# A change to a kernel

A Trainium2 kernel in raw Bass. Each change is traced through the code before it is run; then its result is given, and at the end why.

## The inputs

From the reference program:

~~~python
kernel_name = 'mk_gnn_preln_d2_gnn_r64_dba9a5'
~~~

The reference program's inputs, by name, type and shape:

~~~text
x: float32 [100000, 16]
src: int32 [50000]
dst: int32 [50000]
edge_attr_16: float32 [50000, 16]
edge_attr_8: float32 [50000, 8]
L0_gnn_W1: float32 [8, 64]
L0_gnn_b1: float32 [64]
L0_gnn_W2: float32 [64, 256]
L0_gnn_b2: float32 [256]
L0_gnn_root: float32 [16, 16]
L0_gnn_bias: float32 [16]
L0_gnn_ln_w: float32 [16]
L0_gnn_ln_b: float32 [16]
L1_gnn_W_msg: float32 [16, 256]
L1_gnn_b_msg: float32 [256]
L1_gnn_W_attn: float32 [16, 256]
L1_gnn_b_attn: float32 [256]
~~~

## The kernel

This version passes the check below. Parts that the changes do not touch are left out, as marked.

~~~python
from contextlib import ExitStack
import concourse.bass as bass
from concourse import mybir
F32 = mybir.dt.float32
I32 = mybir.dt.int32
BF16 = mybir.dt.bfloat16
ALU = mybir.AluOpType
ACT = mybir.ActivationFunctionType
X = mybir.AxisListType.X
N = 100000
E = 50000
C = 16
P = 125
T = E // P
CT = 8
CE = CT * P
NCH = T // CT
NP = N // P
NS = NP // NCH
W = C * C
HID = 64
K8 = 8
ENDS = 2 * T
EP = 100
EG = ENDS // EP
SPLITC = E // 8 // (NCH // 2)
NB = 10
NN = NP // NB
EPS = 1e-5
SKIP = float(1 << 20)
BIG = 3.0e38
LINKS1 = 52
STEPS = NCH * 4
class Chain:
    def __init__(self, sem):
        self.sem, self.count, self.loop = sem, 0, None
    def next(self):
        self.count += 1
        if self.loop is None:
            return self.count
        i, first, per = self.loop
        return i * per + (self.count - first * per)
    def enter(self, i, first, per):
        self.loop = (i, first, per)
        self.start = self.count
    def leave(self, times):
        per = self.loop[2]
        assert self.count - self.start == per, (self.count, self.start, per)
        self.count = self.start + times * per
        self.loop = None
def gnn_kernel(nc, x, src_cols, dst, dst_cols, ends, end_cols, ea16T, ea8T, W1, b1, W2, b2, root, bias, ln_w, ln_b,
               Wm, bm, Wa, ba, ident, fold, out, part=2):
    agg_tab = nc.dram_tensor("agg_tab", [N, C + 1], F32, kind="Internal").ap()
    ft_tab = nc.dram_tensor("ft_tab", [N, C], F32, kind="Internal").ap()
    x1_tab = nc.dram_tensor("x1_tab", [N, C], F32, kind="Internal").ap()
    stack_tab = nc.dram_tensor("stack_tab", [6 * C, E], BF16, kind="Internal").ap()
    flag_tab = nc.dram_tensor("flag_tab", [E], F32, kind="Internal").ap()
    row_tab = nc.dram_tensor("row_tab", [4, T, 2, W], F32, kind="Internal").ap()
    with ExitStack() as ctx:
        def sb(name, shape, dt=F32):
            return ctx.enter_context(nc.sbuf_tensor(name, shape, dt))
        def sem(name):
            return ctx.enter_context(nc.semaphore(name))
        def sem2(name):
            return [sem(f"{name}_even"), sem(f"{name}_odd")]
        hb = sb("hb", [P, NP * C])
        ident_sb = sb("ident_sb", [128, 128])
        fold_sb = sb("fold_sb", [128, C])
# ... lines 69 to 73 left out
        ones_row = sb("ones_row", [1, P])
        lnw_sb = sb("lnw_sb", [P, C])
        lnb_sb = sb("lnb_sb", [P, C])
        wf_sb = sb("wf_sb", [C + 1, 2 * W])
# ... lines 78 to 86 left out
        ARENA = 27400
        arena = sb("arena", [128, ARENA])
        place = [0]
        def carve(rows, cols, dt=F32):
            words = cols if dt != BF16 else cols // 2
            a = arena[0:rows, place[0]:place[0] + words]
            place[0] += words
            assert place[0] <= ARENA, place[0]
            return a if dt == F32 else a.bitcast(dt)
        rr = carve(P, NP * C)
        base = place[0]
        xin = [carve(P, (CT + NS) * C).rearrange("p (t c) -> p t c", c=C) for _ in range(2)]
# ... lines 99 to 111 left out
        hT = carve(128, 2 * P).rearrange("p (g e) -> p g e", g=2)
        spx = carve(128, SPLITC)
        spr = carve(128, SPLITC)
        spb = carve(128, 3 * SPLITC, BF16).rearrange("p (k n) -> p k n", k=3)
        end_seg = carve(EP, EG * (C + 1)).rearrange("p (g c) -> p g c", g=EG)
        cen = carve(128, C)
        top0 = place[0]
        place[0] = 0
        d_i = carve(P, T, I32)
        d_next = carve(P, T, I32)
        d_first = carve(P, T, I32)
        d_last = carve(P, T, I32)
        c1, c2, c3, c4 = (carve(P, T) for _ in range(4))
        dn = carve(100, 500, I32)
        dq = carve(100, 500)
        e_b = carve(128, ENDS, I32)
        e_c = carve(EP, EG, I32)
        e_n = carve(EP, EG, I32)
        e_1 = carve(EP, EG)
        e_2 = carve(EP, EG)
        assert place[0] <= base
        place[0] = top0
        zero = carve(P, NP * (C + 1) // 8)
        place[0] = base
        ag = [carve(P, NN * (C + 1)).rearrange("p (n c) -> p n c", n=NN) for _ in range(2)]
        xn = [carve(P, NN * C).rearrange("p (n c) -> p n c", n=NN) for _ in range(2)]
        nt = carve(P, NN * C).rearrange("p (n c) -> p n c", n=NN)
        nq = carve(P, NN * C).rearrange("p (n c) -> p n c", n=NN)
        nz = [carve(P, NN * C).rearrange("p (n c) -> p n c", n=NN) for _ in range(2)]
        ns = [carve(P, NN * C).rearrange("p (n c) -> p n c", n=NN) for _ in range(1)]
        nst = carve(P, 6 * NN).rearrange("p (k n) -> p k n", k=6)
        place[0] = 0
        src1 = [carve(P, CT, I32) for _ in range(2)]
        rows1 = [carve(P, CT * C).rearrange("p (t c) -> p t c", c=C) for _ in range(2)]
        h1 = [carve(P, CT * C).rearrange("p (t c) -> p t c", c=C) for _ in range(2)]
        sq1 = carve(P, CT * C).rearrange("p (t c) -> p t c", c=C)
        st1 = carve(P, 4 * CT).rearrange("p (k t) -> p k t", k=4)
        stk = [carve(6 * C + 3, CE, BF16) for _ in range(2)]
        flg = [carve(128, CE) for _ in range(2)]
        dsb = [carve(P, CE, I32) for _ in range(2)]
        dc1 = [carve(P, 2 * CT).rearrange("p (k t) -> p k t", k=2) for _ in range(2)]
        sc1 = [carve(P, CT, I32) for _ in range(2)]
        base1 = place[0]
        Sm = [carve(P, CT * P).rearrange("p (t e) -> p t e", t=CT) for _ in range(2)]
        Lm = [carve(P, CT * P).rearrange("p (t e) -> p t e", t=CT) for _ in range(2)]
        En = [carve(P, 4 * W).rearrange("p (t m w) -> p t m w", t=2, m=2) for _ in range(8)]
        Mx = [carve(128, 4 * P).rearrange("p (h e) -> p h e", h=2) for _ in range(2)]
        MT = [carve(P, 2 * W).rearrange("p (t w) -> p t w", t=2) for _ in range(2)]
        dd = [carve(P, 2 * W).rearrange("p (t w) -> p t w", t=2) for _ in range(2)]
        ex = [carve(P, 2 * W).rearrange("p (t w) -> p t w", t=2) for _ in range(2)]
        lnd = [carve(P, 2 * W).rearrange("p (t w) -> p t w", t=2) for _ in range(2)]
        Rd = [carve(P, 2 * W).rearrange("p (t w) -> p t w", t=2) for _ in range(2)]
        at = carve(P, 2 * W).rearrange("p (t w) -> p t w", t=2)
        wv = [carve(P, 2 * W).rearrange("p (t w) -> p t w", t=2) for _ in range(2)]
        arow = [carve(2, 2 * W) for _ in range(2)]
        vr = [carve(P, 2 * C).rearrange("p (t c) -> p t c", t=2) for _ in range(2)]
# ... lines 168 to 178 left out
        place[0] = base1
        fin = [carve(P, NN * C) for _ in range(3)]
        bank = [ctx.enter_context(nc.psum_tensor(f"bank{i}", [128, 512], F32)) for i in range(8)]
        s_const = sem("s_const")
# ... lines 183 to 198 left out
        s_wf = sem("s_wf")
        l0_x = sem2("l0_x")
        l0_in = sem2("l0_in")
        l0_got = sem2("l0_got")
        l0_z = sem("l0_z")
        l0_h = sem("l0_h")
        l0_w = sem("l0_w")
        l0_prod = sem("l0_prod")
        l0_hx = sem("l0_hx")
        l0_ht = sem("l0_ht")
        l0_htc = sem("l0_htc")
        l0_root = sem("l0_root")
        l0_rootc = sem("l0_rootc")
        l0_msg = sem("l0_msg")
        l0_seg = sem("l0_seg")
        l0_segc = sem("l0_segc")
        l0_sc = sem("l0_sc")
        l0_put = sem2("l0_put")
        l0_gate = sem("l0_gate")
        sp_in = sem("sp_in")
        sp_done = sem("sp_done")
        sp_out = sem("sp_out")
        l0_run = sem("l0_run")
        l0_runT = sem("l0_runT")
        l0_runc = sem("l0_runc")
        l0_end = sem("l0_end")
        n_in = sem2("n_in")
        n_sq = sem("n_sq")
        n_sqd = sem("n_sqd")
        n_z = sem("n_z")
        n_silu = sem("n_silu")
        n_x1 = sem("n_x1")
        n_out = sem("n_out")
        l1_in = sem2("l1_in")
        l1_got = sem2("l1_got")
        l1_gate = sem("l1_gate")
        l1_sp = sem("l1_sp")
        l1_ones = sem("l1_ones")
        l1_pre = sem("l1_pre")
        l1_A = sem("l1_A")
        l1_e = sem("l1_e")
        l1_T = sem("l1_T")
        l1_M = sem("l1_M")
        l1_MT = sem("l1_MT")
        l1_MTc = sem("l1_MTc")
        l1_B = sem("l1_B")
        l1_d = sem("l1_d")
        l1_ex = sem("l1_ex")
        l1_D = sem("l1_D")
        l1_ln = sem("l1_ln")
        l1_R = sem("l1_R")
        l1_w = sem("l1_w")
        l1_F = sem("l1_F")
        l1_idx = sem2("l1_idx")
        l1_sc = sem("l1_sc")
        l1_S = sem("l1_S")
        l1_L = sem("l1_L")
        l1_ac = sem("l1_ac")
        l1_rowd = sem2("l1_rowd")
        l1_rowl = sem2("l1_rowl")
        l1_rowa = sem2("l1_rowa")
        b_in = sem("b_in")
        b_row = sem("b_row")
        b_T = sem("b_T")
        b_Tc = sem("b_Tc")
        l1_Fc = sem("l1_Fc")
        l1_put = sem2("l1_put")
        b_d = sem("b_d")
        b_x = sem("b_x")
# ... lines 268 to 274 left out
        def wait_pos(eng, s, value):
            if not (isinstance(value, int) and value <= 0):
                eng.wait_ge(s, value)
        def valid(i, k):
            return not isinstance(i, int) or 0 <= 8 * i + k < STEPS
        def run_slots(eng, slot, chain=None, links=0):
            turns = STEPS // 8
            for k in range(16):
# ... lines 283 to 294 left out
        def both(a):
            return a.rearrange("p (t w) -> p t w", t=2)
        block = ctx.enter_context(nc.Block())
        def bcast_rows(ap, rows, cols):
            return ap.rearrange("(a n) -> a n", a=1).broadcast_to([rows, cols])
        x_part = x.rearrange("(p n) c -> p (n c)", p=P)
        @block.sync
        def _(sp):
            def load(i, b):
# ... lines 304 to 307 left out
                sp.dma_start(xin[b][:, CT:, :].rearrange("p t c -> p (t c)"),
                             x_part[:, bass.ds(c * NS * C, NS * C)]).then_inc(l0_x[b], 16)
                if not (isinstance(i, int) and i == 0):
                    sp.wait_ge(l0_msg, c - 1)
# ... lines 312 to 318 left out
                                 ).then_inc(sp_in, 16)
            load(0, 0)
            for dst_ap, src_ap in (
                (d_i, dst_cols), (d_first, bcast_rows(dst_cols[0, :], P, T)),
                (d_last, bcast_rows(dst_cols[P - 1, :], P, T)), (dn, dst.rearrange("(p n) -> p n", p=100)),
                (e_b, bcast_rows(ends[0:ENDS], 128, ENDS)), (e_c, end_cols[0:EP, :]),
                (e_n, end_cols[EP:2 * EP, :]),
            ):
                sp.dma_start(dst_ap, src_ap).then_inc(s_dload, 16)
            sp.wait_ge(s_pad, 1)
            sp.dma_start(d_next[0:P - 1, :], dst_cols[1:P, :]).then_inc(s_dload, 16)
            for dst_ap, src_ap in (
                (w1_sb[:, :], W1), (b1_sb[:, :], b1.rearrange("(h a) -> h a", a=1)), (w2_sb[0:HID, :], W2),
                (w2_sb[HID:HID + 1, :], b2.rearrange("(a n) -> a n", a=1)), (lnb_sb[:, :], bcast_rows(ln_b, P, C)),
                (ident_sb[:, :], ident),
            ):
                sp.dma_start(dst_ap, src_ap).then_inc(s_const, 16)
            load(0, 1)
            with sp.Fori(1, NCH // 2) as i:
                load(i, 0)
                load(i, 1)
            sp.wait_ge(l0_put[0], 128 * (NCH // 2))
            sp.wait_ge(l0_put[1], 128 * (NCH // 2))
            sp.wait_ge(l0_end, 16 * EG)
            sp.wait_ge(l0_rootc, NCH)
            sp.wait_ge(sp_out, 96 * (NCH // 2))
            for k in range(NB):
                if k >= 2:
                    sp.wait_ge(n_x1, k - 1)
                sp.dma_start(ag[k % 2].rearrange("p n c -> p (n c)"),
                             agg_tab.rearrange("(p n) c -> p (n c)", p=P)[:, k * NN * (C + 1):(k + 1) * NN * (C + 1)]
                             ).then_inc(n_in[k % 2], 16)
                sp.dma_start(xn[k % 2].rearrange("p n c -> p (n c)"), x_part[:, k * NN * C:(k + 1) * NN * C]
                             ).then_inc(n_in[k % 2], 16)
            if part == 1:
                return
            sp.wait_ge(n_x1, NB)
            sp.wait_ge(n_out, 16 * NB)
            def load1(i, k):
                c, b = 2 * i + k // 4, (k % 8) // 4
                wait_pos(sp, l1_A, 8 * (c - 1))
                sp.sem_inc(l1_sp, 1)
                wait_pos(sp, l1_M, 4 * (c - 1))
                sp.sem_inc(l1_sp, 1)
                sp.dma_start(stk[b][0:6 * C, :], stack_tab[:, bass.ds(c * CE, CE)]).then_inc(l1_in[b], 16)
                sp.dma_start(flg[b], bcast_rows(flag_tab[bass.ds(c * CE, CE)], 128, CE)).then_inc(l1_in[b], 16)
                sp.dma_start(dsb[b], bcast_rows(dst[bass.ds(c * CE, CE)], P, CE)).then_inc(l1_in[b], 16)
            def load_idx(i, k):
                c, b = 2 * i + k // 4, (k % 8) // 4
                wait_pos(sp, l1_pre, c - 1)
                sp.sem_inc(l1_sp, 1)
                sp.dma_start(src1[b], src_cols[:, bass.ds(c * CT, CT)]).then_inc(l1_idx[b], 16)
            def rows_of(m, i, k):
                return row_tab[m, bass.ds(16 * i + 2 * k, 2), :, :].rearrange("t q w -> q t w")
            def slot(i, k):
                if k % 4 == 1 and valid(i, k + 3):
                    load1(i, k + 3)
                if k % 4 == 2 and valid(i, k + 6):
                    load_idx(i, k + 6)
                if valid(i, k - 3):
# ... lines 379 to 407 left out
            sp.wait_ge(b_put, 16 * EG)
            for k in range(NB + 2):
                if k < NB:
                    if k >= 3:
                        sp.wait_ge(f_out[k % 3], 16 * (k // 3))
                    sp.dma_start(fin[k % 3], ft_tab.rearrange("(p n) c -> p (n c)", p=P)[:, k * NN * C:(k + 1) * NN * C]
                                 ).then_inc(f_in[k % 3], 16)
                if k >= 2:
                    j = k - 2
                    sp.wait_ge(f_sum, j + 1)
                    sp.dma_start(out.rearrange("(p n) c -> p (n c)", p=P)[:, j * NN * C:(j + 1) * NN * C], fin[j % 3]
                                 ).then_inc(f_out[j % 3], 16)
            for k in range(3):
                sp.wait_ge(f_out[k], 16 * len(range(k, NB, 3)))
        @block.gpsimd
        def _(pool):
            pool.memset(root_sb[:, :], 0.0).then_inc(s_root0, 1)
            pool.memset(zero, 0.0).then_inc(s_zero, 1)
            def gather(i, b):
                pool.wait_ge(l0_x[b], 32 * (i + 1))
                pool.sem_inc(l0_gate, 1)
                for t in range(CT):
                    pool.indirect_dma_start(out=xin[b][:, t, :], out_offset=None, in_=x,
                                            in_offset=bass.IndirectOffsetOnAxis(ap=src0[b][:, t:t + 1], axis=0)
                                            ).then_inc(l0_got[b], 16)
            def scatter(i, b):
                pool.wait_ge(s_zeroed, 128)
                pool.wait_ge(l0_segc, 2 * i + b + 1)
                pool.wait_ge(l0_sc, 2 * i + b + 1)
                pool.sem_inc(l0_gate, 1)
                for t in range(CT):
                    pool.indirect_dma_start(out=agg_tab, out_offset=bass.IndirectOffsetOnAxis(ap=sc0[b][:, t:t + 1], axis=0),
                                            in_=segs[b][:, t, :], in_offset=None,
                                            bounds_check=N - 1, oob_is_err=False).then_inc(l0_put[b], 16)
            gather(0, 0)
            gather(0, 1)
            with pool.Fori(1, NCH // 2) as i:
                gather(i, 0)
                scatter(i - 1, 0)
                gather(i, 1)
                scatter(i - 1, 1)
            scatter(NCH // 2 - 1, 0)
            scatter(NCH // 2 - 1, 1)
            pool.wait_ge(l0_runc, 1)
            for g in range(EG):
                pool.indirect_dma_start(out=agg_tab, out_offset=bass.IndirectOffsetOnAxis(ap=idx_e[:, g:g + 1], axis=0),
                                        in_=end_seg[:, g, :], in_offset=None,
                                        bounds_check=N - 1, oob_is_err=False).then_inc(l0_end, 16)
            for k in range(NB):
                pool.wait_ge(n_silu, k + 1)
                pool.wait_ge(n_in[k % 2], 32 * (k // 2 + 1))
                pool.tensor_tensor(hb[:, k * NN * C:(k + 1) * NN * C], ns[0].rearrange("p n c -> p (n c)"),
                                   xn[k % 2].rearrange("p n c -> p (n c)"), ALU.add).then_inc(n_x1, 1)
            if part == 1:
                return
            pool.wait_ge(s_zeroed_ft, 128)
            pool.wait_ge(n_out, 16 * NB)
            def gather1(i, d):
                b = d % 2
                pool.wait_ge(l1_idx[b], 16 * (i + d // 2 + 1))
                wait_pos(pool, l1_pre, 2 * i + d - 1)
                pool.sem_inc(l1_gate, 1)
                for t in range(CT):
                    pool.indirect_dma_start(out=rows1[b][:, t, :], out_offset=None, in_=x1_tab,
                                            in_offset=bass.IndirectOffsetOnAxis(ap=src1[b][:, t:t + 1], axis=0)
                                            ).then_inc(l1_got[b], 16)
            def scatter1(i, d):
                b = d % 2
                pool.wait_ge(l1_Fc, 2 * i + d + 1)
                pool.wait_ge(l1_sc, 2 * i + d + 1)
                pool.sem_inc(l1_gate, 1)
                for t in range(CT):
                    pool.indirect_dma_start(out=ft_tab, out_offset=bass.IndirectOffsetOnAxis(ap=sc1[b][:, t:t + 1], axis=0),
                                            in_=fts[b][:, t, :], in_offset=None,
                                            bounds_check=N - 1, oob_is_err=False).then_inc(l1_put[b], 16)
            for c in range(3):
                gather1(0, c)
            with pool.Fori(1, NCH // 2 - 1) as i:
                gather1(i, 1)
                scatter1(i, -2)
# ... lines 488 to 490 left out
            for c in range(NCH - 4, NCH):
                scatter1(0, c)
            pool.wait_ge(b_fc, 1)
            for g in range(EG):
                pool.indirect_dma_start(out=ft_tab, out_offset=bass.IndirectOffsetOnAxis(ap=idx_e[:, g:g + 1], axis=0),
                                        in_=end_ft[:, g, :], in_offset=None,
                                        bounds_check=N - 1, oob_is_err=False).then_inc(b_put, 16)
        @block.tensor
# ... lines 499 to 501 left out
            def weights(i, b, s):
                c = 2 * i + b
                if not (isinstance(i, int) and i == 0 and b == 0 and s < 2):
                    pe.wait_ge(l0_prod, 4 * c + s - 1)
                for k in range(2):
                    t = 2 * s + k
                    ins = pe.matmul(bank[s % 2][0:P, k * W:(k + 1) * W], hid[b][:, t * P:(t + 1) * P], w2_sb[:, :],
                                    start=True, stop=True)
                ins.then_inc(l0_w, 1)
            def hidden(i, d):
                b, c = d % 2, 2 * i + d
                pe.wait_ge(l0_in[b], 32 * (i + d // 2 + 1))
                wait_pos(pe, l0_h, c)
                for k in range(2):
                    ins = pe.matmul(bank[2 + k][0:HID, 0:CE // 2], w1_sb[:, :], ea8[b][:, k * CE // 2:(k + 1) * CE // 2],
                                    start=True, stop=True)
                ins.then_inc(l0_z, 1)
# ... lines 519 to 570 left out
            def edge_weights(i, k):
                b, s = (k % 8) // 4, k % 4
                n = 8 * i + k
                if s == 0:
                    if isinstance(i, int):
                        pe.wait_ge(l1_in[b], 48 * (n // 8 + 1))
                    else:
                        pe.wait_ge(l1_in[b], 48 * (i + k // 8 + 1))
                for t in range(2):
                    wait_pos(pe, l1_e, 2 * n + t - 1)
                    pe.matmul(bank[t][0:P, :], stk[b][:, (2 * s + t) * P:(2 * s + t + 1) * P], wstack[:, :],
                              start=True, stop=True).then_inc(l1_A, 1)
# ... lines 583 to 652 left out
        def _(act):
            def clear(tab, w, zeroed):
                eighth = NP * w // 8
                for k in range(8):
                    act.dma_start(tab.rearrange("(p n) c -> p (n c)", p=P)[:, k * eighth:(k + 1) * eighth],
                                  zero[:, 0:eighth]).then_inc(zeroed, 16)
# ... lines 659 to 661 left out
            act.dma_start(bias_row[0:1, :].rearrange("a (n c) -> a n c", c=C),
                          bias.rearrange("(a b n) -> a b n", a=1, b=1).broadcast_to([1, 8, C])).then_inc(s_rootl, 16)
            act.wait_ge(s_zero, 1)
            clear(agg_tab, C + 1, s_zeroed)
            for dst_ap, src_ap in (
                (lnw_sb[:, :], bcast_rows(ln_w, P, C)), (fold_sb[:, :], fold), (wf_sb[0:C, 0:W], Wm),
                (wf_sb[0:C, W:2 * W], Wa), (wf_sb[C:C + 1, 0:W], bm.rearrange("(a n) -> a n", a=1)),
                (wf_sb[C:C + 1, W:2 * W], ba.rearrange("(a n) -> a n", a=1)),
# ... lines 670 to 676 left out
            def hidden(i, d):
                b, c = d % 2, 2 * i + d
                act.wait_ge(l0_z, c + 1)
                wait_pos(act, l0_w, 4 * (c - 1))
                for k in range(2):
                    ins = nc.scalar.activation(hid[b][0:HID, k * CE // 2:(k + 1) * CE // 2],
                                               bank[2 + k][0:HID, 0:CE // 2], ACT.Silu, bias=b1_sb[:, 0:1])
                ins.then_inc(l0_h, 1)
            def chunk(i, b, last=False):
# ... lines 686 to 692 left out
                act.wait_ge(l0_root, c + 1)
                nc.scalar.activation(rr[:, bass.ds(c * NS * C, NS * C)], bank[5][0:P, 0:NS * C],
                                     ACT.Copy).then_inc(l0_rootc, 1)
                act.wait_ge(l0_seg, c + 1)
                if not (isinstance(i, int) and i == 0):
                    act.wait_ge(l0_put[b], 128 * i)
                nc.scalar.activation(bound0[:, bass.ds(c * 2 * CT, 2 * CT)], bank[7][0:C + 1, 0:2 * CT], ACT.Copy)
                nc.scalar.activation(segs[b].rearrange("p t c -> p (t c)"), bank[6][0:P, 0:CT * (C + 1)],
                                     ACT.Copy).then_inc(l0_segc, 1)
                if b == 1:
                    act.wait_ge(sp_done, i + 1)
                    for j, k in enumerate((0, 0, 1, 1, 0, 2)):
                        act.dma_start(stack_tab[j * C:(j + 1) * C, :].rearrange("c (b n) -> (c b) n", b=8)
                                      [:, bass.ds(i * SPLITC, SPLITC)], spb[:, k, :]).then_inc(sp_out, 16)
            hidden(0, 0)
            chunk(0, 0)
            chunk(0, 1)
            clear(ft_tab, C, s_zeroed_ft)
            act.wait_ge(s_wsplit, 1)
            for j, k in enumerate((0, 1, 0, 1, 2, 0)):
                act.dma_start(wstack[j * C:(j + 1) * C, :], wpart[0:C, k, :]).then_inc(s_wstack, 16)
            for k in range(3):
                act.dma_start(wstack[6 * C + k:6 * C + k + 1, :], wpart[C:C + 1, k, :]).then_inc(s_wstack, 16)
            with act.Fori(1, NCH // 2 - 1) as i:
                chunk(i, 0)
                chunk(i, 1)
            chunk(NCH // 2 - 1, 0)
            chunk(NCH // 2 - 1, 1, last=True)
            act.wait_ge(l0_runT, 1)
            nc.scalar.activation(end_seg.rearrange("p g c -> p (g c)"), bank[6][0:EP, 0:EG * (C + 1)],
                                 ACT.Copy).then_inc(l0_runc, 1)
            for k in range(NB):
                act.wait_ge(n_sq, k + 1)
                nc.scalar.activation(nq, nt, ACT.Square).then_inc(n_sqd, 1)
                act.wait_ge(n_z, k + 1)
                if k:
                    act.wait_ge(n_x1, k)
                nc.scalar.activation(ns[0], nz[k % 2], ACT.Silu).then_inc(n_silu, 1)
                if k:
                    act.dma_start(x1_tab.rearrange("(p n) c -> p (n c)", p=P)[:, (k - 1) * NN * C:k * NN * C],
                                  hb[:, (k - 1) * NN * C:k * NN * C]).then_inc(n_out, 16)
            act.wait_ge(n_x1, NB)
            act.dma_start(x1_tab.rearrange("(p n) c -> p (n c)", p=P)[:, (NB - 1) * NN * C:],
                          hb[:, (NB - 1) * NN * C:]).then_inc(n_out, 16)
            if part == 1:
                act.dma_start(out.rearrange("(p n) c -> p (n c)", p=P), hb[:, :]).then_inc(n_out, 16)
                act.wait_ge(n_out, 16 * (NB + 1))
            if part == 1:
                return
            act.preload_act_table_set("natural_log_exp_and_others")
            def slot(i, k):
                if k == 0:
                    act.preload_act_table_set("natural_log_exp_and_others")
                if valid(i, k - 4):
                    n, q = 8 * i + k - 4, k % 2
                    act.wait_ge(l1_D, n + 1)
                    wait_pos(act, l1_rowl[q], 8 * (n - k % 2))
                    wait_pos(act, l1_w, n - 1)
                    nc.scalar.activation(lnd[q], both(bank[5][0:P, :]), ACT.Ln).then_inc(l1_ln, 1)
                    act.wait_ge(l1_ln, n + 1)
                    nc.scalar.activation(Rd[q], lnd[q], ACT.Exp, scale=-1.0).then_inc(l1_R, 1)
                if valid(i, k - 2):
                    n, q = 8 * i + k - 2, k % 2
                    act.wait_ge(l1_MT, n + 1)
                    wait_pos(act, l1_B, n - 1)
                    nc.scalar.activation(MT[q], both(bank[3][0:P, :]), ACT.Copy).then_inc(l1_MTc, 1)
                if k % 4 == 1 and valid(i, k - 1):
# ... lines 760 to 796 left out
        def _(dve):
            ch = Chain(s_dve)
            V = nc.vector
            def link(ins):
                ins.then_inc(s_dve, 1)
                dve.wait_ge(s_dve, ch.next())
            def rstd(y, v, t, total):
                link(V.tensor_scalar(v, total, 1.0 / C, EPS, ALU.mult, ALU.add))
                link(V.tensor_scalar(y.bitcast(I32), v.bitcast(I32), -0.5, 1597463007.0, ALU.mult, ALU.add))
                for _ in range(3):
                    link(V.scalar_tensor_tensor(t, y, -0.5, v, ALU.mult, ALU.mult))
                    link(V.tensor_tensor(t, t, y, ALU.mult))
                    link(V.scalar_tensor_tensor(y, t, 1.5, y, ALU.add, ALU.mult))
            def wide(a, rows):
                return a.rearrange("p (n a) -> p n a", a=1).broadcast_to([P, rows, C])
            V.memset(d_next, -1).then_inc(s_pad, 1)
            for b in range(2):
# ... lines 814 to 825 left out
            link(V.scalar_tensor_tensor(c4, c1, -SKIP, c3, ALU.add, ALU.mult))
            link(V.tensor_scalar(col_i.rearrange("p c t -> p (c t)"), c4, SKIP, None, ALU.add))
            V.memset(same_e[:, 0:1], 0.0)
            V.memset(live_e[:, :], 1.0)
# ... lines 830 to 835 left out
            link(V.scalar_tensor_tensor(e_2, e_2, -SKIP, e_1, ALU.add, ALU.mult))
            link(V.tensor_scalar(idx_e[:, :], e_2, SKIP, None, ALU.add))
            V.memset(dq.rearrange("p (t e) -> p t e", e=P)[:, :, 0:1], 0.0)
            d3 = dn.rearrange("p (t e) -> p t e", e=P)
            link(V.tensor_tensor(dq.rearrange("p (t e) -> p t e", e=P)[:, :, 1:], d3[:, :, 1:], d3[:, :, :-1],
                                 ALU.is_equal))
            link(V.tensor_scalar(dq, dq, 2.0, -1.0, ALU.mult, ALU.add))
            V.tensor_scalar(dq, dq, BIG, None, ALU.mult).then_inc(s_flag, 1)
            V.memset(sc0[0], 0).then_inc(s_cols, 1)
            def centre(a, rows, groups, nth):
                m = cen[0:rows, 0:groups]
                a3 = a.rearrange("p (g o) -> p g o", o=C)
                link(V.tensor_reduce(m, a3, X, ALU.add))
                V.scalar_tensor_tensor(a3, m.rearrange("p (g a) -> p g a", a=1).broadcast_to([rows, groups, C]),
                                       -1.0 / C, a3, ALU.mult, ALU.add).then_inc(s_rootok, 1)
                dve.wait_ge(s_rootok, nth)
# ... lines 852 to 856 left out
            R = CT + NS
            def layernorm(xi):
                tot, v, y, t = (st[:, k, :] for k in range(4))
                link(V.tensor_reduce(tot, xi, X, ALU.add))
                link(V.scalar_tensor_tensor(xi, wide(tot, R), -1.0 / C, xi, ALU.mult, ALU.add))
                link(V.tensor_tensor(sq, xi, xi, ALU.mult))
                link(V.tensor_reduce(tot, sq, X, ALU.add))
                rstd(y, v, t, tot)
                return y
            def chunk(i, b):
# ... lines 867 to 870 left out
                if not (isinstance(i, int) and i == 0 and b == 0):
                    dve.wait_ge(l0_ht, c)
                V.scalar_tensor_tensor(hx, xin[b], 0.0, wide(y, R), ALU.max, ALU.mult).then_inc(l0_hx, 1)
                dve.wait_ge(l0_hx, c + 1)
                V.tensor_tensor(hb[:, bass.ds(c * NS * C, NS * C)].rearrange("p (n c) -> p n c", c=C), hx[:, CT:, :],
                                lnb_sb[:, :].rearrange("p (a c) -> p a c", a=1).broadcast_to([P, NS, C]), ALU.add)
                link(V.tensor_copy(dc0, col_f[:, bass.ds(c, 1), 0, :].rearrange("p a t -> p (a t)")))
                if not (isinstance(i, int) and i == 0):
                    dve.wait_ge(l0_seg, c - 1)
                dve.wait_ge(l0_in[b], 32 * (i + 1))
                V.tensor_tensor(S0[b], dstb[b].rearrange("p (t e) -> p t e", e=P),
                                dc0.rearrange("p (t a) -> p t a", a=1).broadcast_to([P, CT, P]), ALU.is_equal)
                for s in range(4):
                    dve.wait_ge(l0_w, 4 * c + s + 1)
                    V.tensor_tensor(prod[s % 2].rearrange("p (r o) -> p r o", o=C),
                                    bank[s % 2][0:P, :].rearrange("p (r o) -> p r o", o=C),
                                    hx[:, 2 * s:2 * s + 2, :].rearrange("p t (c a) -> p (t c) a", a=1)
                                    .broadcast_to([P, 2 * C, C]), ALU.mult).then_inc(l0_prod, 1)
                    dve.wait_ge(l0_prod, 4 * c + s + 1)
                    ins = V.tensor_reduce(msg[b][:, 2 * s:2 * s + 2, 0:C],
# ... lines 891 to 897 left out
                    if not (isinstance(i, int) and i == 0):
                        dve.wait_ge(sp_out, 96 * i)
                    link(V.tensor_copy(spb[:, 0, :], spx))
                    link(V.tensor_tensor(spr, spx, spb[:, 0, :], ALU.subtract))
                    link(V.tensor_copy(spb[:, 1, :], spr))
                    link(V.tensor_tensor(spr, spr, spb[:, 1, :], ALU.subtract))
                    V.tensor_copy(spb[:, 2, :], spr).then_inc(sp_done, 1)
            before = ch.count
            chunk(0, 0)
            chunk(0, 1)
            per = ch.count - before
            dve.wait_ge(s_wf, 16 * 6)
            link(V.tensor_copy(wpart[:, 0, :], wf_sb[:, :]))
            link(V.tensor_tensor(wres[:, :], wf_sb[:, :], wpart[:, 0, :], ALU.subtract))
            link(V.tensor_copy(wpart[:, 1, :], wres[:, :]))
            link(V.tensor_tensor(wres[:, :], wres[:, :], wpart[:, 1, :], ALU.subtract))
            V.tensor_copy(wpart[:, 2, :], wres[:, :]).then_inc(s_wsplit, 1)
            with dve.Fori(1, NCH // 2) as i:
                ch.enter(i, 1, per)
                chunk(i, 0)
                chunk(i, 1)
            ch.leave(NCH // 2 - 1)
            dve.wait_ge(l0_segc, NCH)
            link(V.tensor_tensor(bound0[:, :], bound0[:, :], live_e[0:C + 1, :], ALU.mult))
            V.tensor_tensor_scan(bound0[:, :], same_e[0:C + 1, :], bound0[:, :], 0.0, ALU.mult, ALU.add
                                 ).then_inc(l0_run, 1)
            for k in range(NB):
                a, z = ag[k % 2], nz[k % 2]
                tot, v, y, t, cnt, rc = (nst[:, j, :] for j in range(6))
                dve.wait_ge(n_in[k % 2], 32 * (k // 2 + 1))
                link(V.tensor_scalar(cnt, a[:, :, C:C + 1].rearrange("p n a -> p (n a)"), 1.0, None, ALU.max))
                link(V.reciprocal(rc, cnt))
                link(V.tensor_tensor(nt, a[:, :, 0:C], wide(rc, NN), ALU.mult))
                link(V.tensor_tensor(nt, nt, rr[:, k * NN * C:(k + 1) * NN * C].rearrange("p (n c) -> p n c", c=C),
                                     ALU.add))
                link(V.tensor_reduce(tot, nt, X, ALU.add))
                link(V.tensor_scalar(tot, tot, -1.0 / C, None, ALU.mult))
                V.tensor_tensor(nt, nt, wide(tot, NN), ALU.add).then_inc(n_sq, 1)
                dve.wait_ge(n_sqd, k + 1)
                link(V.tensor_reduce(tot, nq, X, ALU.add))
                rstd(y, v, t, tot)
                link(V.tensor_tensor(nt, nt, wide(y, NN), ALU.mult))
                link(V.tensor_tensor(nt, nt, lnw_sb[:, :].rearrange("p (a c) -> p a c", a=1)
                                     .broadcast_to([P, NN, C]), ALU.mult))
                if k >= 2:
                    dve.wait_ge(n_silu, k - 1)
                V.tensor_tensor(z, nt, hb[:, k * NN * C:(k + 1) * NN * C].rearrange("p (n c) -> p n c", c=C),
                                ALU.add).then_inc(n_z, 1)
                dve.wait_ge(n_z, k + 1)
            if part == 1:
                return
            dve.wait_ge(n_x1, NB)
            for b in range(2):
                ins = V.memset(stk[b][6 * C:6 * C + 3, :], 1.0)
            ins.then_inc(l1_ones, 1)
            def prelude(i, b):
                c = 2 * i + b
                xi = rows1[b]
                dve.wait_ge(l1_got[b], 128 * (i + 1))
                tot, v, y, t = (st1[:, j, :] for j in range(4))
                link(V.tensor_reduce(tot, xi, X, ALU.add))
                link(V.tensor_scalar(tot, tot, -1.0 / C, None, ALU.mult))
                link(V.tensor_tensor(xi, xi, wide(tot, CT), ALU.add))
                link(V.tensor_tensor(sq1, xi, xi, ALU.mult))
                link(V.tensor_reduce(tot, sq1, X, ALU.add))
                rstd(y, v, t, tot)
                link(V.tensor_tensor(sq1, xi, wide(y, CT), ALU.mult))
                wait_pos(dve, l1_L, c - 1)
                V.tensor_scalar(h1[b], sq1, 0.0, None, ALU.max).then_inc(l1_pre, 1)
                link(V.tensor_copy(dc1[b], col_f[:, bass.ds(c, 1), :, :].rearrange("p a k t -> p (a k) t")))
            def same_segment(i, b):
                c = 2 * i + b
                wait_pos(dve, l1_F, 4 * (c - 1))
                V.tensor_tensor(Sm[b], dsb[b].rearrange("p (t e) -> p t e", e=P),
                                dc1[b][:, 0, :].rearrange("p (t a) -> p t a", a=1).broadcast_to([P, CT, P]),
                                ALU.is_equal).then_inc(l1_S, 1)
            def slot(i, k):
                if valid(i, k) and k % 4 == 0:
                    prelude(i, k // 4)
                if valid(i, k):
                    n, b, s = 8 * i + k, k // 4, k % 4
                    wait_pos(dve, l1_rowd[k % 2], 16 * (n - 6 - k % 2))
                    for t in range(2):
                        dve.wait_ge(l1_A, 2 * n + t + 1)
                        V.tensor_tensor(En[k % 8][:, t, :, :].rearrange("p m (i o) -> p m i o", o=C),
                                        bank[t][0:P, :].rearrange("p (m i o) -> p m i o", m=2, o=C),
                                        h1[b][:, 2 * s + t, :].rearrange("p (m i o) -> p m i o", m=1, o=1)
                                        .broadcast_to([P, 2, C, C]), ALU.mult).then_inc(l1_e, 1)
                if valid(i, k) and k % 4 == 1:
                    same_segment(i, k // 4)
# ... lines 988 to 1019 left out
            link(V.tensor_scalar(bm_sf, same_e[:, :], 2.0, -1.0, ALU.mult, ALU.add))
            V.tensor_scalar(bm_nf, bm_nf, BIG, None, ALU.mult)
            V.memset(bm_c[:, :, 0:1], 0.0)
            link(V.tensor_scalar(bm_sf, bm_sf, BIG, None, ALU.mult))
            for h in range(2):
                link(V.tensor_tensor(bm_m[:, h, :], bound1[:, 0, h, :], bm_nf, ALU.min))
                link(V.tensor_tensor_scan(bm_x[:, h, :], bm_sf, bm_m[:, h, :], 0.0, ALU.min, ALU.max))
                link(V.tensor_tensor(bm_c[:, h, 1:], bm_x[:, h, :-1], bm_x[:, h, 1:], ALU.subtract))
                link(V.tensor_scalar(bm_c[:, h, :], bm_c[:, h, :], 0.0, None, ALU.min))
                ins = V.tensor_tensor(bm_w[:, h, :], bm_m[:, h, :], bm_x[:, h, :], ALU.subtract)
            ins.then_inc(b_d, 1)
# ... lines 1031 to 1039 left out
            ins.then_inc(b_q, 1)
            for k in range(NB):
                dve.wait_ge(f_in[k % 3], 16 * (k // 3 + 1))
                V.tensor_tensor(fin[k % 3], fin[k % 3], hb[:, k * NN * C:(k + 1) * NN * C], ALU.add).then_inc(f_sum, 1)
_OUTS = [((N, C), 'float32')]
PART = 2
def kernel(**inputs):
# ... lines 1047 to 1054 left out
    sent = {
# ... lines 1056 to 1063 left out
        "fold": _np.tile(_np.eye(C, dtype=_np.float32), (8, 1)),
    }
    arrays, args = {}, []
    for name, value in sent.items():
        value = _np.ascontiguousarray(value)
        arrays[f"in_{name}_dram"] = value
        args.append(nc.dram_tensor(f"in_{name}_dram", value.shape, _mybir.dt.from_np(value.dtype),
                                   kind="ExternalInput").ap())
    for i, (shape, dtype) in enumerate(_OUTS):
        args.append(nc.dram_tensor(f"out_{i}_dram", shape, _mybir.dt.from_np(_np.dtype(dtype)),
# ... lines 1074 to 1078 left out
~~~

## The check

Each version is built for the chip and then run in the instruction-level simulator with its race detector on. The run must end, and the outputs must be finite and agree with the reference within bounds. A version can fail by a data race, a semaphore race, a deadlock, NaN or inf, wrong values, a read of memory that it has not written, or a refusal by the build. The simulator fills memory that was never written with NaN and refuses most reads of bytes that still belong to an earlier tile.

## Change 1, to the kernel above

~~~diff
--- before.py
+++ after.py
@@ -135,10 +135,9 @@
         place[0] = base
         ag = [carve(P, NN * (C + 1)).rearrange("p (n c) -> p n c", n=NN) for _ in range(2)]
         xn = [carve(P, NN * C).rearrange("p (n c) -> p n c", n=NN) for _ in range(2)]
-        nt = carve(P, NN * C).rearrange("p (n c) -> p n c", n=NN)
+        nt = [carve(P, NN * C).rearrange("p (n c) -> p n c", n=NN) for _ in range(3)]
         nq = carve(P, NN * C).rearrange("p (n c) -> p n c", n=NN)
-        nz = [carve(P, NN * C).rearrange("p (n c) -> p n c", n=NN) for _ in range(2)]
-        ns = [carve(P, NN * C).rearrange("p (n c) -> p n c", n=NN) for _ in range(1)]
+        ns = [carve(P, NN * C) for _ in range(2)]
         nst = carve(P, 6 * NN).rearrange("p (k n) -> p k n", k=6)
         place[0] = 0
         src1 = [carve(P, CT, I32) for _ in range(2)]
@@ -223,8 +222,10 @@
         l0_runc = sem("l0_runc")
         l0_end = sem("l0_end")
         n_in = sem2("n_in")
+        n_row = sem("n_row")
         n_sq = sem("n_sq")
-        n_sqd = sem("n_sqd")
+        n_y = sem("n_y")
+        n_w = sem("n_w")
         n_z = sem("n_z")
         n_silu = sem("n_silu")
         n_x1 = sem("n_x1")
@@ -344,6 +345,7 @@
             sp.wait_ge(sp_out, 96 * (NCH // 2))
             for k in range(NB):
                 if k >= 2:
+                    sp.wait_ge(n_row, k - 1)
                     sp.wait_ge(n_x1, k - 1)
                 sp.dma_start(ag[k % 2].rearrange("p n c -> p (n c)"),
                              agg_tab.rearrange("(p n) c -> p (n c)", p=P)[:, k * NN * (C + 1):(k + 1) * NN * (C + 1)]
@@ -453,11 +455,24 @@
                 pool.indirect_dma_start(out=agg_tab, out_offset=bass.IndirectOffsetOnAxis(ap=idx_e[:, g:g + 1], axis=0),
                                         in_=end_seg[:, g, :], in_offset=None,
                                         bounds_check=N - 1, oob_is_err=False).then_inc(l0_end, 16)
-            for k in range(NB):
+            def weigh(k):
+                r = nt[k % 3]
+                pool.wait_ge(n_y, k + 1)
+                pool.tensor_tensor(r, r, lnw_sb[:, :].rearrange("p (a c) -> p a c", a=1).broadcast_to([P, NN, C]),
+                                   ALU.mult).then_inc(n_w, 1)
+                pool.wait_ge(n_w, k + 1)
+                pool.tensor_tensor(r, r, hb[:, k * NN * C:(k + 1) * NN * C].rearrange("p (n c) -> p n c", c=C),
+                                   ALU.add).then_inc(n_z, 1)
+            def residual(k):
                 pool.wait_ge(n_silu, k + 1)
                 pool.wait_ge(n_in[k % 2], 32 * (k // 2 + 1))
-                pool.tensor_tensor(hb[:, k * NN * C:(k + 1) * NN * C], ns[0].rearrange("p n c -> p (n c)"),
+                pool.tensor_tensor(hb[:, k * NN * C:(k + 1) * NN * C], ns[k % 2],
                                    xn[k % 2].rearrange("p n c -> p (n c)"), ALU.add).then_inc(n_x1, 1)
+            for k in range(NB):
+                weigh(k)
+                if k:
+                    residual(k - 1)
+            residual(NB - 1)
             if part == 1:
                 return
             pool.wait_ge(s_zeroed_ft, 128)
@@ -721,16 +736,22 @@
             act.wait_ge(l0_runT, 1)
             nc.scalar.activation(end_seg.rearrange("p g c -> p (g c)"), bank[6][0:EP, 0:EG * (C + 1)],
                                  ACT.Copy).then_inc(l0_runc, 1)
-            for k in range(NB):
-                act.wait_ge(n_sq, k + 1)
-                nc.scalar.activation(nq, nt, ACT.Square).then_inc(n_sqd, 1)
-                act.wait_ge(n_z, k + 1)
+            for k in range(NB + 1):
+                if k < NB:
+                    act.wait_ge(n_row, k + 1)
+                    if k:
+                        act.wait_ge(n_y, k)
+                    nc.scalar.activation(nq, nt[k % 3], ACT.Square).then_inc(n_sq, 1)
                 if k:
-                    act.wait_ge(n_x1, k)
-                nc.scalar.activation(ns[0], nz[k % 2], ACT.Silu).then_inc(n_silu, 1)
-                if k:
-                    act.dma_start(x1_tab.rearrange("(p n) c -> p (n c)", p=P)[:, (k - 1) * NN * C:k * NN * C],
-                                  hb[:, (k - 1) * NN * C:k * NN * C]).then_inc(n_out, 16)
+                    act.wait_ge(n_z, k)
+                    if k >= 3:
+                        act.wait_ge(n_x1, k - 2)
+                    nc.scalar.activation(ns[(k - 1) % 2], nt[(k - 1) % 3].rearrange("p n c -> p (n c)"),
+                                         ACT.Silu).then_inc(n_silu, 1)
+                if k >= 2:
+                    act.wait_ge(n_x1, k - 1)
+                    act.dma_start(x1_tab.rearrange("(p n) c -> p (n c)", p=P)[:, (k - 2) * NN * C:(k - 1) * NN * C],
+                                  hb[:, (k - 2) * NN * C:(k - 1) * NN * C]).then_inc(n_out, 16)
             act.wait_ge(n_x1, NB)
             act.dma_start(x1_tab.rearrange("(p n) c -> p (n c)", p=P)[:, (NB - 1) * NN * C:],
                           hb[:, (NB - 1) * NN * C:]).then_inc(n_out, 16)
@@ -921,29 +942,28 @@
             link(V.tensor_tensor(bound0[:, :], bound0[:, :], live_e[0:C + 1, :], ALU.mult))
             V.tensor_tensor_scan(bound0[:, :], same_e[0:C + 1, :], bound0[:, :], 0.0, ALU.mult, ALU.add
                                  ).then_inc(l0_run, 1)
-            for k in range(NB):
-                a, z = ag[k % 2], nz[k % 2]
-                tot, v, y, t, cnt, rc = (nst[:, j, :] for j in range(6))
+            cnt, rc, tot, v, y, t = (nst[:, j, :] for j in range(6))
+            def mean_and_root(k):
+                a, r = ag[k % 2], nt[k % 3]
                 dve.wait_ge(n_in[k % 2], 32 * (k // 2 + 1))
                 link(V.tensor_scalar(cnt, a[:, :, C:C + 1].rearrange("p n a -> p (n a)"), 1.0, None, ALU.max))
                 link(V.reciprocal(rc, cnt))
-                link(V.tensor_tensor(nt, a[:, :, 0:C], wide(rc, NN), ALU.mult))
-                link(V.tensor_tensor(nt, nt, rr[:, k * NN * C:(k + 1) * NN * C].rearrange("p (n c) -> p n c", c=C),
-                                     ALU.add))
-                link(V.tensor_reduce(tot, nt, X, ALU.add))
-                link(V.tensor_scalar(tot, tot, -1.0 / C, None, ALU.mult))
-                V.tensor_tensor(nt, nt, wide(tot, NN), ALU.add).then_inc(n_sq, 1)
-                dve.wait_ge(n_sqd, k + 1)
+                if k >= 3:
+                    dve.wait_ge(n_silu, k - 2)
+                link(V.tensor_tensor(r, a[:, :, 0:C], wide(rc, NN), ALU.mult))
+                V.tensor_tensor(r, r, rr[:, k * NN * C:(k + 1) * NN * C].rearrange("p (n c) -> p n c", c=C),
+                                ALU.add).then_inc(n_row, 1)
+            def normalise(k):
+                dve.wait_ge(n_sq, k + 1)
                 link(V.tensor_reduce(tot, nq, X, ALU.add))
                 rstd(y, v, t, tot)
-                link(V.tensor_tensor(nt, nt, wide(y, NN), ALU.mult))
-                link(V.tensor_tensor(nt, nt, lnw_sb[:, :].rearrange("p (a c) -> p a c", a=1)
-                                     .broadcast_to([P, NN, C]), ALU.mult))
-                if k >= 2:
-                    dve.wait_ge(n_silu, k - 1)
-                V.tensor_tensor(z, nt, hb[:, k * NN * C:(k + 1) * NN * C].rearrange("p (n c) -> p n c", c=C),
-                                ALU.add).then_inc(n_z, 1)
-                dve.wait_ge(n_z, k + 1)
+                V.tensor_tensor(nt[k % 3], nt[k % 3], wide(y, NN), ALU.mult).then_inc(n_y, 1)
+                dve.wait_ge(n_y, k + 1)
+            mean_and_root(0)
+            for k in range(NB):
+                if k + 1 < NB:
+                    mean_and_root(k + 1)
+                normalise(k)
             if part == 1:
                 return
             dve.wait_ge(n_x1, NB)
~~~

### Trace

1. Hunks in order.
   - Carves: `nt` grows from one buffer to three, `nz` goes, and `ns` becomes two flat buffers.
   - Semaphores: `n_row`, `n_y`, `n_w` are new and `n_sqd` goes.
   - SP load loop: an extra `sp.wait_ge(n_row, k - 1)`.
   - Pool: new `weigh(k)` and `residual(k)`, run as weigh(k), then residual(k-1).
   - ACT: loop to NB + 1, with Square of row k, Silu of row k-1 and store of row k-2.
   - DVE: split into `mean_and_root(k)` and `normalise(k)`, with mean_and_root one row ahead. The mean subtraction is dropped.

2. Space. NN = 800 / 10 = 80, so one row buffer is 80 * 16 = 1280 words. `base` follows `rr`, at 12800. From there: ag 2720, xn 2560, nt 3840, nq 1280, ns 2560, nst 480, in all 13440. The end is 26240 words, under ARENA = 27400. The old end was 24960. The carve assertion holds.

3. New overlap from that growth. `nst` now lies at words 25760 to 26240. `zero` takes 1700 words from `top0`, and the assertion bounds `top0` by 25700. Lines 99 to 111 are left out, so `top0` itself is unknown. If it exceeds 24060, `nst` falls in `zero`. The ACT queue's `clear(ft_tab, C, s_zeroed_ft)` reads `zero`, and the printed wait on `s_zeroed_ft` is Pool's, after this phase. The Trainium skill's page "DMA: Bandwidth & Descriptors" says completion is not FIFO per issuing engine, so later ACT transfers finishing prove nothing about that read. This remains a possible race that depends on unseen lines.

4. Row buffer reuse. Row j writes `nt[j % 3]` after `n_silu >= j - 2`, which means Silu of row j-3 is complete. For j = 3 that is n_silu 1, row 0. Silu(0) follows weigh(0) through n_z, and Square(0) is earlier on ACT's FIFO queue. Reuse is ordered.

5. `nq`. Square(k) waits for `n_y >= k`. Normalise(k-1) increments n_y after its reduction of `nq`, and the `link` after that reduction is waited for. For k = 1, n_y 1 covers row 0. Square reads `nt[k % 3]` after n_row k+1, and normalise overwrites it only after n_sq k+1. All closed.

6. `ns`. At ACT's trip k, row k-1 is written. For k = 3, row 2 reuses `ns[0]`, read by residual(0), and `act.wait_ge(n_x1, 1)` covers it. For k = 10, row 9 reuses `ns[1]` from row 7, and n_x1 8 covers that.

7. Pool operands. `nt`, `lnw_sb`, `hb`, `ns` and `xn` are all SBUF. In weigh, the second instruction reads what the first wrote, with `pool.wait_ge(n_w, k + 1)` between. DVE read `lnw_sb` and `hb` in this phase before, so its earlier waits reach Pool through n_y. Residual(k) overwrites hb's slice k after n_silu k+1, which implies n_z k+1, so weigh(k)'s read is complete.

8. Mean subtraction. Is the row already centred? `centre` subtracts a group mean over C outputs, and `cen` holds 16 groups on up to 128 rows, wide enough for `w2_sb`. If W2 with b2, root and bias are all centred, every row sums to zero and the removed pair was redundant. The calls at 852-856 are left out, so this is plausible but not proved.

9. SP buffer reuse. Load k overwrites `ag[k % 2]` and `xn[k % 2]`. It needs the row k-2 readers: n_row k-1 for ag and n_x1 k-1 for xn. Both are waited for, so the bytes are safe. Whether the waits can be met needs the first trips.

10. First trips. SP issues loads 0 and 1, leaving n_in[0] = 32 and n_in[1] = 32. At k = 2 SP waits for n_row >= 1 and then n_x1 >= 1.
    - DVE: mean_and_root(0) sets n_row 1. Trip k = 0 runs mean_and_root(1), n_row 2, then normalise(0), which needs n_sq 1. ACT supplies that after n_row 1. n_y becomes 1.
    - Pool: weigh(0) passes on n_y 1 and raises n_z to 1.
    - ACT trip 1: n_row 2 and n_y 1 hold, Square(1) raises n_sq to 2, n_z 1 holds, and Silu(0) raises n_silu to 1.
    - ACT trip 2 then waits for n_row 3.

11. Next trip. DVE at k = 1 runs `mean_and_root(k + 1)`, row 2, before `normalise(1)`. Its first line is `dve.wait_ge(n_in[k % 2], 32 * (k // 2 + 1))`, here n_in[0] >= 64. Only load 2 supplies those increments, and SP holds it for `n_x1 >= 1`. Only `residual` increments n_x1, and Pool's order is weigh(0), weigh(1), residual(0). weigh(1) begins with `pool.wait_ge(n_y, k + 1)`, n_y >= 2. n_y 2 comes from normalise(1), which stands behind mean_and_root(2) in DVE's program.

12. Does anything break the circle? n_silu 1 is already there, but Pool cannot reach residual(0) past weigh(1)'s wait. SP issues both the ag and xn loads of row 2 only after the n_x1 wait, so n_in[0] stays at 32. No other printed line increments n_x1, n_y or n_in. The final values are n_in[0] = 32, n_x1 = 0, n_y = 1, n_row = 2. ACT also stays at n_row >= 3. The cycle does not depend on timing: DVE row 2 → SP load 2 → Pool residual(0) → weigh(1) → DVE normalise(1) → DVE row 2.

13. Weighing. The four-link wait cycle is certain on every schedule, at row 2 of ten. The `zero` against `nst` overlap could be met earlier, at the first write of `cnt`, but it depends on an unseen address and on unseen waits. Centring is moot if the run never gets past row 2. The forecast is a hang, found in the node phase.

Verdict before the run: it deadlocks (chance of passing: 3 in 100).

### Result

The version deadlocked.

~~~text
DeadlockException: Deadlock detected!
simulate(): machine quiescent with 19 timeline(s) still parked — deadlock:
  core 0 I-1112: parked on SemWait { wait: SyncWait { sync_type: semaphore, id: 151, ant_name: Some("n_y"), wait_mode: sem_ge_imm, wait_value: Some(2), wait_reg: None }, receive_overhead_ns: 35 }
  core 0 I-148: parked on SemWait { wait: SyncWait { sync_type: semaphore, id: 155, ant_name: Some("n_x1"), wait_mode: sem_ge_imm, wait_value: Some(1), wait_reg: None }, receive_overhead_ns: 0 }
  core 0 I-1866: parked on SemWait { wait: SyncWait { sync_type: semaphore, id: 163, ant_name: Some("l1_ones"), wait_mode: sem_ge_imm, wait_value: Some(1), wait_reg: None }, receive_overhead_ns: 12 }
  core 0 I-3241: parked on SemWait { wait: SyncWait { sync_type: semaphore, id: 149, ant_name: Some("n_row"), wait_mode: sem_ge_imm, wait_value: Some(3), wait_reg: None }, receive_overhead_ns: 4 }
  core 0 I-4498: parked on SemWait { wait: SyncWait { sync_type: semaphore, id: 147, ant_name: Some("n_in_even"), wait_mode: sem_ge_imm, wait_value: Some(64), wait_reg: None }, receive_overhead_ns: 7 }
[cut]
~~~

## Trying a fix

Steps 11 and 12 found this: the printed parks include Pool on `n_y` 2, SP on `n_x1` 1, ACT on `n_row` 3 and DVE on `n_in_even` 64. Running `residual(k - 1)` before `weigh(k)` frees load 2 and keeps DVE one row ahead.

~~~diff
--- before.py
+++ after.py
@@ -470,7 +470,7 @@
                                    xn[k % 2].rearrange("p n c -> p (n c)"), ALU.add).then_inc(n_x1, 1)
             for k in range(NB):
-                weigh(k)
                 if k:
                     residual(k - 1)
+                weigh(k)
             residual(NB - 1)
             if part == 1:
~~~

`residual(0)` needs only `n_silu` 1, which ACT's trip 1 supplies after `n_row` 2, `n_y` 1 and `n_z` 1. Then `n_x1` 1 releases load 2, and later rows repeat this through row 9. Counts and space are unchanged. Two doubts that the hang may have hidden remain: `nst` may overlap `zero`, and the dropped mean rests on left-out calls of `centre`. Both look likelier harmless than not. Chance of passing: 83 in 100.

The patched version passed the check.

The run confirms that the hang is gone and that the row counts close; the patched version was not run on a chip. The swap cures the fault but puts `weigh(k)` behind Silu of row k-1. Calling `normalise(k)` before `mean_and_root(k + 1)` would break the circle too, without the lookahead. "needs only `n_silu` 1" is false: `residual(0)` also waits for `n_in[0]` >= 32, already met. The doubts about `zero` and `centre` guess at left-out lines.

## Why change 1 failed

The rule comes from the code: each engine passes its waits in program order, and no printed line outside the circle makes the increments that it waits for. ACT is a victim: its Silu(0) is already issued.

Before the change DVE finished row 1, up to `n_z`, before it asked for row 2, and Pool's residual stood behind no wait for a later row. A chip would hang too, since the semaphores can never reach those values.

The trace in hindsight. The forecast before the run was right, and steps 10 to 12 decided it. Step 13 has a false count, "four-link wait cycle": the circle printed in step 12 has five links, on three engines.

Step 3 goes too far with "prove nothing about that read". Within one ring a later packet's write comes after an earlier packet's read. The `sp_out` transfers that ACT issues after the clear therefore order its read of `zero` on the rings they share, and SP waits for all of `sp_out` before the first load. The address of `top0` stays unseen.

Step 8 guessed at centring from `centre`. The patched version keeps the same carves and still has no mean subtraction, so the check accepts both there; that settles nothing about the chip.

To carry over. When a loop is software-pipelined so that one engine asks for row k + 1 before finishing row k, check every load bundled on the same semaphore or behind the same issuing wait: a buffer released late, here `xn`, can hold back one needed early, here `ag`. Check also that the release does not stand, in its own engine's program order, behind a wait for work that the asking engine does only after the load, as `residual(0)` stood behind `weigh(1)`.
